# A change to a kernel

A Trainium2 kernel in raw Bass. Each change is traced through the code before it is run; then its result is given, and at the end why.

## The inputs

From the reference program:

~~~python
kernel_name = 'mk_vit_tower_d1_tok_img2048_r4_6f97e8'
~~~

The reference program's inputs, by name, type and shape:

~~~text
x: float32 [16, 256, 64, 2]
L0_tok_log_dt: float32 [256]
L0_tok_B_ri: float32 [256, 64, 2]
L0_tok_inv_A_real: float32 [256, 64]
L0_tok_A_imag: float32 [256, 64]
L0_attn_wq: float32 [512, 512]
L0_attn_wk: float32 [512, 512]
L0_attn_wv: float32 [512, 512]
L0_attn_wo: float32 [512, 512]
L0_ffn_router_w: float32 [32, 512]
L0_ffn_e_bias: float32 [32]
L0_ffn_W_gate: float32 [32, 512, 256]
L0_ffn_W_up: float32 [32, 512, 256]
L0_ffn_W_down: float32 [32, 256, 512]
L0_ffn_shared_gate: float32 [512, 512]
L0_ffn_shared_up: float32 [512, 512]
L0_ffn_shared_down: float32 [512, 512]
~~~

## The kernel

This version passes the check below. Parts that the changes do not touch are left out, as marked.

~~~python
import numpy as np
import concourse.bass as bass
from concourse import mybir
from contextlib import ExitStack
F32 = mybir.dt.float32
BF16 = mybir.dt.bfloat16
F32R = mybir.dt.float32r
I32 = mybir.dt.int32
U32 = mybir.dt.uint32
ALU = mybir.AluOpType
ACT = mybir.ActivationFunctionType
AX = mybir.AxisListType
P = 128
NB, S, D = 16, 256, 512
T = NB * S
NT = T // P
# ... lines 17 to 21 left out
START = 4
# ... lines 23 to 28 left out
def start(eng, made):
    for s in made:
        eng.sem_inc(s, START)
class Chain:
    def __init__(self, eng, sem):
        self.eng, self.sem, self.base, self.n = eng, sem, 0, 0
# ... lines 35 to 37 left out
    def wait(self):
        self.eng.wait_ge(self.sem, self.base + self.n + START)
# ... lines 40 to 42 left out
    def enter(self, i, per):
        self.outer, self.per = self.base + self.n, per
        self.base, self.n = self.outer + i * per, 0
    def leave(self, trips):
        assert self.n == self.per, (self.n, self.per)
        self.base, self.n = self.outer + self.per * trips, 0
def state_space(nc, c_in, params, h_dram):
    with ExitStack() as ctx:
        sb = lambda name, shape, dt=F32: ctx.enter_context(nc.sbuf_tensor(name, shape, dt))
# ... lines 52 to 76 left out
        def _(sp):
            start(sp, made)
            sp.dma_start(prm[:, :, :], params[:, :, :]).then_inc(prm_in, 16)
            with sp.Fori(0, NCHUNK // 2) as i:
                for u in range(2):
                    sp.wait_ge(c_free[u], i + START)
                    sp.dma_start(cin[:, u], c_in[:, bass.ds(i * (2 * JG) + u * JG, JG), :, :]).then_inc(c_loaded[u], 16)
        @block.scalar
        def _(act):
# ... lines 86 to 88 left out
            with act.Fori(0, NCHUNK // 2) as i:
                for u in range(2):
# ... lines 91 to 96 left out
                    for h2 in range(2):
                        for a in range(NHI):
                            p0 = h2 * 64 + a * NB
                            j0 = i * (2 * JG) + u * JG
                            dst = h_dram.rearrange("(c j e) d -> e c j d", c=NB, e=2)[
                                h2, :, bass.ds(j0, JG), a * LO:(a + 1) * LO]
# ... lines 103 to 106 left out
        def _(dve):
# ... lines 108 to 163 left out
            with dve.Fori(0, NCHUNK // 2) as i:
                ch.enter(i, 2 * 39)
                for u in range(2):
                    js = bass.ds(i * (2 * JG) + u * JG, JG)
# ... lines 168 to 174 left out
                    dve.sem_inc(c_free[u], 1)
# ... lines 176 to 181 left out
                    dve.sem_inc(qw_ready[u], 1)
                ch.leave(NCHUNK // 2)
        @block.tensor
        def _(pe):
            with pe.Fori(0, NCHUNK // 2) as i:
                for u in range(2):
                    pe.wait_ge(qw_ready[u], i + 1 + START)
                    pe.wait_ge(kout_ready[u], i * 4 + START)
                    pe.sem_inc(pe_turns, 1)
# ... lines 191 to 203 left out
def layernorm_stats(nc, ctx, name):
    sb = lambda n, shape: ctx.enter_context(nc.sbuf_tensor(name + n, shape, F32))
    return sb("_stat", [P, NT, 6]), sb("_mv", [P, NT, 2]), sb("_rstd", [P, NT])
def attention(nc, res, h_dram, wqkvo, rope_tab, ident_in, identb_in, mask_in, headmask_in):
    with ExitStack() as ctx:
        sb = lambda name, shape, dt=F32: ctx.enter_context(nc.sbuf_tensor(name, shape, dt))
# ... lines 210 to 267 left out
        def turns(eng, body, enter=None, leave=None):
            body(Turn("first", -1))
            with eng.Fori(0, LOOP) as i:
                if enter:
                    enter(i)
                body(Turn("loop", i))
# ... lines 274 to 287 left out
        def _(pool):
            def body(t):
                if t.projects():
# ... lines 291 to 295 left out
                    pool.sem_inc(pool_pace, 1)
# ... lines 297 to 344 left out
        def _(dve):
# ... lines 346 to 351 left out
            for k in range(NT):
# ... lines 353 to 356 left out
            for k in range(NT):
                ch.did(v.bn_aggr(mv[:, k, :], stat[:, k, :]))
            ch.wait()
            dve.sem_inc(rstd_ready, 1)
# ... lines 361 to 363 left out
            dve.sem_inc(setup, 1)
            def body(t):
                G = lambda g: t.b * NG + g
                B1 = t.b + 1
                for g in range(NG):
                    if t.attends():
# ... lines 370 to 375 left out
                        if g == 0:
                            for u in range(2):
                                n, before = t.pj(f"O{u}")
                                dve.wait_ge(pj_full[n], before + 1 + START)
                                slot = res[:, bass.ds(t.b * 2 + u, 1), :] if t.kind == "loop" else res[:, t.b * 2 + u:t.b * 2 + u + 1, :]
                                v.tensor_tensor(slot, pj[n][:, :].unsqueeze(1), slot, ALU.add).then_inc(pj_free[n], 1)
                    if g == 0 and t.projects():
                        for u in range(2):
                            k = B1 * 2 + u
                            at = (lambda a: a[:, bass.ds(k, 1)]) if t.kind == "loop" else (lambda a: a[:, k:k + 1])
                            src = res[:, bass.ds(k + 2, 1), :] if t.kind == "loop" else res[:, k + 2:k + 3, :]
# ... lines 387 to 424 left out
            with dve.Fori(0, LOOP) as i:
                ch.enter(i, NG * (3 + 1) + 4 * 3)
                body(Turn("loop", i))
# ... lines 428 to 498 left out
                            last = nc.tensor.transpose(pta[:, h, :], p0[:, h, :], ident[:])
                        last.then_inc(pta_full, 1)
                        pe.wait_ge(p_ready, G(g) * 2 + 2 + START)
                        pe.wait_ge(ptb_free, G(g) + START)
                        for h in range(GH):
                            last = nc.tensor.transpose(ptb[:, h, :], p1[:, h, 0:P], ident[:])
                        last.then_inc(ptb_full, 1)
                        pe.wait_ge(pta_free, G(g) * 2 + 1 + START)
                        for h in range(GH):
                            last = nc.tensor.transpose(pta[:, h, :], p1[:, h, P:S], ident[:])
                        last.then_inc(pta_full, 1)
                        if g == 0:
                            pe.wait_ge(vcur_ready, t.b + 1 + START)
                        pe.wait_ge(ptb_free, G(g) + 1 + START)
                        pe.wait_ge(oT_ready, G(g) + START)
                        for k in range(2):
                            if k == 1:
                                pe.wait_ge(pta_free, G(g) * 2 + 2 + START)
                            for h in range(GH):
                                rows = slice(32 * h, 32 * h + 32)
                                head = slice((g * GH + h) * DH, (g * GH + h + 1) * DH)
                                src = pt1[:, h, :] if k else pt0[:, h, :]
                                cols = slice(P, S) if k else slice(0, S)
                                mm(od[rows, 0, cols], vcur[:, k, head], src, start=(k == 0), stop=(k == 1), skip_group_check=True)
                                last = mm(od[rows, 1, cols], ones[:], src, start=False, stop=(k == 1), skip_group_check=True)
                        last.then_inc(od_full, 1)
            turns(pe, body)
            pe.wait_ge(oT_ready, NB * NG + START)
            n, before = Turn("last", NB - 1).pj("O0")
            for u in range(2):
                pe.wait_ge(pj_free[u], before + 1 + START)
                out_proj(u, u)
NE, NGRP, GE = 32, 8, 4
TOPG, TOPK = 3, 4
CAP = -(-5 * T // (4 * NE))
HALF = CAP // 2
DI = 256
ROUTE_SCALE = 2.5
PER_BLOCK = 82
FAR = 1 << 20
def feed_forward(nc, res, rw_in, bias_in, ident_in, tri_in, ones_in, iota_in, shared_w, xn_dram, table, out):
    TQ = 4
    TB = TQ * P
    NBLK = T // TB
    with ExitStack() as ctx:
        sb = lambda name, shape, dt=F32: ctx.enter_context(nc.sbuf_tensor(name, shape, dt))
        sem, made = semaphores(nc, ctx)
        rw = sb("rw", [P, NG, NE])
        rwh = sb("rwh", [P, NG, NE], F32R)
        rwl = sb("rwl", [P, NG, NE], F32R)
        bias = sb("bias", [P, NE])
        ident = sb("ident2", [P, P])
        tri = sb("tri", [P, P], BF16)
        ones = sb("ones2", [P, P], BF16)
        iota = sb("iota", [P, 3, NE])
        w = sb("w_shared", [P, 3, NG, D])
        wh = sb("wh_shared", [P, 3, NG, D], F32R)
        wl = sb("wl_shared", [P, 3, NG, D], F32R)
        stat, mv = sb("stat2", [P, TQ, 6]), sb("mv2", [P, TQ, 2])
        vare, half, rstd = sb("vare2", [P, TQ]), sb("half2", [P, TQ]), sb("rstd2", [P, TQ])
        xn = sb("xn2", [P, TQ, D])
        xh = sb("xh2", [P, NG, TB], F32R)
        xl = sb("xl2", [P, NG, TB], F32R)
        lgT = sb("lgT", [NE, TB])
        score = sb("score", [P, TQ, NE])
        sc = sb("sc", [P, TQ, NE])
        ga = sb("ga", [P, 4, TQ * NGRP])
        gs = sb("gs", [P, TQ, NGRP])
        gpick = sb("gpick", [P, 2, TQ, NGRP])
        gmask = sb("gmask", [P, TQ, NGRP])
        gcand = sb("gcand", [P, TQ, NGRP])
        best = sb("best", [P, 2, TQ])
        cand = sb("cand", [P, 2, TQ, NE])
        oh = sb("oh", [P, TOPK, TQ, NE])
        picked = sb("picked", [P, TQ, TOPK, NE])
        chosenb = sb("chosenb", [P, TQ, NE], BF16)
        place = sb("place", [P, TQ, NE])
        carry = sb("carry", [P, NE])
        wsel = sb("wsel", [P, TQ, TOPK])
        wsum = sb("wsum", [P, TQ])
# ... lines 579 to 585 stand in the diff
        hh = sb("hh", [P, NG, TB], F32R)
        hl = sb("hl", [P, NG, TB], F32R)
        ys = sb("ys", [P, 2, D])
        bank = lambda name, shape: ctx.enter_context(nc.psum_tensor(name, shape, F32))
        tp = [bank("tp0", [P, TB]), bank("tp1", [P, TB])]
        pg = [bank(f"pg{u}", [P, TB]) for u in range(2)]
        pu = [bank(f"pu{u}", [P, TB]) for u in range(2)]
        py = [bank(f"py{u}", [P, D]) for u in range(2)]
        two = lambda name: [sem(f"{name}{u}") for u in range(2)]
        small_in, w_in, w_split, chain = sem("small_in"), [sem(f"w_in{k}") for k in range(3)], sem("w_split"), sem("ffn_dve")
        wh_done, pool_set, empty_out = sem("wh_done"), sem("pool_set"), sem("empty_out")
        mv_ready, rstd_ready, xn_ready, xn_stored = sem("mv_ready"), sem("rstd_ready"), sem("xn2_ready"), sem("xn2_stored")
        tp_full, tp_free, xh_ready = two("tp_full"), two("tp_free"), sem("xh_ready")
        lgT_ready, score_ready, chosen_ready = sem("lgT_ready"), sem("score_ready"), sem("chosen_ready")
        gu_full, sg_ready, h_ready, hf_ready, hh_ready = two("gu_full"), two("sg_ready"), sem("h_ready"), two("hf_ready"), sem("hh_ready")
        py_full, py_free, ys_free = two("py_full"), two("py_free"), two("ys_free")
        slots_ready, scattered, out_stored = sem("slots_ready"), sem("scattered"), sem("out_stored")
        pace_p, pace_a = sem("ffn_pool_pace"), sem("ffn_act_pace")
        slots_out = ctx.enter_context(nc.semaphore("slots_out"))
        block = ctx.enter_context(nc.Block())
        def turns(eng, body, enter=None, leave=None):
            body("first", -1)
            with eng.Fori(0, NBLK - 1) as i:
                if enter:
                    enter(i)
                body("loop", i)
                if leave:
                    leave()
            body("last", NBLK - 1)
        def tp_use(name, n):
            if name == "count":
                return 0, n * 4 + 3
            k = ["x0", "x1", "x2", "x3", "lg", "lt"].index(name)
            return k % 2, (n * 4 if k % 2 == 0 else n * 3) + k // 2
        @block.sync
        def _(sp):
            start(sp, made)
            for dst, src in ((ident, ident_in), (rw, rw_in), (bias, bias_in), (tri, tri_in), (ones, ones_in), (iota, iota_in)):
                sp.dma_start(dst[:], src[:]).then_inc(small_in, 16)
            for k in range(3):
                sp.dma_start(w[:, k], shared_w[:, k]).then_inc(w_in[k], 16)
            sp.wait_ge(pool_set, 2 + START)
            sp.dma_start(table.rearrange("(p s) c -> p (s c)", p=P), empty[:]).then_inc(empty_out, 16)
            xrows = xn_dram.rearrange("(t p) d -> p t d", p=P)
            rows = out.rearrange("(t p) d -> p t d", p=P)
            def body(kind, n):
                if kind != "last":
                    sp.wait_ge(xn_ready, (n + 1) * TQ + TQ + START)
                    dst = xrows[:, bass.ds(n * TQ + TQ, TQ), :] if kind == "loop" else xrows[:, 0:TQ, :]
                    sp.dma_start(dst, xn[:]).then_inc(xn_stored, 16)
                if kind != "first":
                    for u in range(2):
                        sp.wait_ge(ys_free[u], n * 2 + 2 + START)
                    at = bass.ds(n * TQ, TQ) if kind == "loop" else slice(n * TQ, n * TQ + TQ)
                    src = bass.ds(n * TQ + 2, TQ) if kind == "loop" else slice(n * TQ + 2, n * TQ + 2 + TQ)
                    sp.dma_start(rows[:, at, :], res[:, src, :]).then_inc(out_stored, 16)
            turns(sp, body)
            sp.wait_ge(xn_stored, 16 * NBLK + START)
            sp.wait_ge(out_stored, 16 * NBLK + START)
            sp.wait_ge(empty_out, 16 + START)
        @block.gpsimd
        def _(pool):
            g = nc.gpsimd
            ev = empty[:].rearrange("p (s c) -> p s c", c=2)
# ... lines 650 to 689 stand in the diff
            mm = nc.tensor.matmul
            def exact(dst, terms):
                parts = [(a[x], b[y]) for a, b in terms for x, y in ((0, 0), (0, 1), (1, 0))]
                for m, (a, b) in enumerate(parts):
                    last = mm(dst, a, b, start=(m == 0), stop=(m == len(parts) - 1))
                return last
            def prepare(n):
                pe.wait_ge(xn_ready, n * TQ + TQ + START)
                for c in range(NG):
                    b, before = tp_use(f"x{c}", n)
                    pe.wait_ge(tp_free[b], before + START)
                    for q in range(TQ):
                        last = nc.tensor.transpose(tp[b][:, q * P:(q + 1) * P], xn[:, q, c * P:(c + 1) * P], ident[:])
                    last.then_inc(tp_full[b], 1)
            def logits(n):
                b, before = tp_use("lg", n)
                pe.wait_ge(tp_free[b], before + START)
                pe.wait_ge(tp_free[1], tp_use("x3", n)[1] + 1 + START)
                exact(tp[b][0:NE, :], [((rwh[:, c, :], rwl[:, c, :]), (xh[:, c, :], xl[:, c, :])) for c in range(NG)]
                      ).then_inc(tp_full[b], 1)
            def scores(n):
                b, before = tp_use("lt", n)
                pe.wait_ge(tp_free[b], before + START)
                pe.wait_ge(lgT_ready, n + 1 + START)
                for q in range(TQ):
                    last = nc.tensor.transpose(tp[b][:, q * NE:(q + 1) * NE], lgT[:, q * P:(q + 1) * P], ident[0:NE, 0:NE])
                last.then_inc(tp_full[b], 1)
            def count(n):
                b, before = tp_use("count", n)
                pe.wait_ge(chosen_ready, n + 1 + START)
                pe.wait_ge(tp_free[b], before + START)
                cnt = tp[b][:, 0:(TQ + 1) * NE].rearrange("p (q e) -> p q e", e=NE)
                for q in range(TQ):
                    mm(cnt[:, TQ, :], ones[:], chosenb[:, q, :], start=(q == 0), stop=(q == TQ - 1))
                mm(cnt[:, 0:TQ, :], tri[:], chosenb[:], start=True, stop=False, skip_group_check=True)
                for q in range(TQ - 1):
                    src = chosenb[:, q:q + 1, :].to_broadcast([P, TQ - 1 - q, NE])
                    last = mm(cnt[:, q + 1:TQ, :], ones[:], src, start=False, stop=(q == TQ - 2), skip_group_check=True)
                last.then_inc(tp_full[b], 1)
            def body(kind, n):
                if kind == "first":
                    prepare(0)
                    pe.wait_ge(w_split, 1 + START)
                    logits(0)
                    scores(0)
                    return
                for f in range(NG):
                    u = f % 2
                    pe.wait_ge(hf_ready[u], n * 2 + f // 2 + START)
                    if kind == "loop" and f == 0 or kind == "last":
                        pe.wait_ge(w_split, 4 + START)
                    for dst, k in ((pg, 0), (pu, 1)):
                        cols = slice(f * P, (f + 1) * P)
# ... lines 743 to 760 stand in the diff
            pe.wait_ge(small_in, 96 + START)
            turns(pe, body)
        @block.scalar
        def _(act):
            A = nc.scalar.activation
            act.wait_ge(small_in, 96 + START)
            A(rwh[:], rw[:], ACT.Copy).then_inc(wh_done, 1)
            def split_high(k):
                act.wait_ge(w_in[k], 16 + START)
                A(wh[:, k], w[:, k], ACT.Copy).then_inc(wh_done, 1)
            def prepare(n):
                for c in range(NG):
                    b, before = tp_use(f"x{c}", n)
                    act.wait_ge(tp_full[b], before + 1 + START)
                    A(xh[:, c, :], tp[b][:], ACT.Copy).then_inc(xh_ready, 1)
            def scores(n):
                b, before = tp_use("lg", n)
                act.wait_ge(tp_full[b], before + 1 + START)
                A(lgT[:], tp[b][0:NE, :], ACT.Copy).then_inc(lgT_ready, 1)
                act.wait_ge(lgT_ready, n + 1 + START)
                act.sem_inc(tp_free[b], 1)
                b, before = tp_use("lt", n)
                act.wait_ge(tp_full[b], before + 1 + START)
                A(score[:].rearrange("p q e -> p (q e)"), tp[b][:, 0:TQ * NE], ACT.Sigmoid).then_inc(score_ready, 1)
                act.wait_ge(score_ready, n + 1 + START)
                act.sem_inc(tp_free[b], 1)
            def body(kind, n):
                if kind == "first":
                    prepare(0)
                    for k in range(3):
                        split_high(k)
                    scores(0)
                    return
                for f in range(NG):
                    u = f % 2
                    act.wait_ge(hf_ready[u], n * 2 + f // 2 + START)
                    act.wait_ge(gu_full[u], n * 2 + (f // 2 + 1) + START)
                    A(sg[:, u], pg[u][:], ACT.Silu).then_inc(sg_ready[u], 1)
                    act.wait_ge(hf_ready[u], n * 2 + (f // 2 + 1) + START)
# ... lines 800 to 806 stand in the diff
                    A(ys[:, u], py[u][:], ACT.Copy).then_inc(py_free[u], 1)
                if kind == "loop":
                    scores(n + 1)
            turns(act, body)
        @block.vector
        def _(dve):
            v = nc.vector
            ch = Chain(dve, chain)
            TT = lambda o, a, b, op: ch.did(v.tensor_tensor(o, a, b, op))
            along = lambda a, m: a.unsqueeze(2).to_broadcast([P, TQ, m])
            row = lambda k, m: iota[:, k:k + 1, 0:m].to_broadcast([P, TQ, m])
            def statistics(kind, n):
                for q in range(TQ):
                    at = bass.ds(n * TQ + (TQ + q + 2), 1) if kind == "loop" else slice(q + 2, q + 3)
                    ch.did(v.bn_stats(stat[:, q, :], res[:, at, :]))
                ch.wait()
                for q in range(TQ):
                    ch.did(v.bn_aggr(mv[:, q, :], stat[:, q, :]))
                ch.wait()
                v.tensor_scalar(vare[:], mv[:, :, 1], 1e-5, None, ALU.add).then_inc(mv_ready, 1)
            def normalise(kind, n):
                dve.wait_ge(xn_stored, (n + 1) * 16 + START)
                dve.wait_ge(tp_full[1], tp_use("x3", n)[1] + 1 + START) if kind == "loop" else None
                dve.wait_ge(rstd_ready, n + 2 + START)
                for q in range(TQ):
                    at = bass.ds(n * TQ + (TQ + q + 2), 1) if kind == "loop" else slice(q + 2, q + 3)
                    v.tensor_scalar(xn[:, q:q + 1, :], res[:, at, :], mv[:, q, 0:1], rstd[:, q:q + 1],
                                    ALU.subtract, ALU.mult).then_inc(xn_ready, 1)
            def lower_x(n):
                for c in range(NG):
                    b, before = tp_use(f"x{c}", n)
                    dve.wait_ge(xh_ready, n * NG + (c + 1) + START)
                    v.tensor_tensor(xl[:, c, :], tp[b][:], xh[:, c, :].bitcast(F32), ALU.subtract).then_inc(tp_free[b], 1)
            def first_best(cand_, best_, pick, values, k, m):
                ch.step(v.tensor_reduce(best_, values, AX.X, ALU.max))
                ch.step(v.tensor_tensor(cand_, values, along(best_, m), ALU.is_equal))
                ch.step(v.tensor_tensor(cand_, cand_, row(k, m), ALU.mult))
                ch.step(v.tensor_reduce(best_, cand_, AX.X, ALU.min))
                ch.step(v.tensor_tensor(pick, row(k, m), along(best_, m), ALU.is_equal))
            four = sc[:].rearrange("p t (g m) -> p (t g) m", m=GE)
            def pick_groups(n):
                dve.wait_ge(score_ready, n + 1 + START)
                ch.step(v.tensor_tensor(sc[:], score[:], bias[:, :].unsqueeze(1).to_broadcast([P, TQ, NE]), ALU.add))
                TT(ga[:, 0], four[:, :, 0], four[:, :, 1], ALU.max)
                TT(ga[:, 1], four[:, :, 2], four[:, :, 3], ALU.max)
                TT(ga[:, 2], four[:, :, 0], four[:, :, 1], ALU.add)
                TT(ga[:, 3], four[:, :, 2], four[:, :, 3], ALU.add)
                ch.wait()
                gsf = gs[:].rearrange("p t g -> p (t g)")
                TT(gsf, ga[:, 0], ga[:, 1], ALU.add)
                TT(ga[:, 2], ga[:, 2], ga[:, 3], ALU.max)
                ch.wait()
                ch.step(v.tensor_tensor(gsf, gsf, ga[:, 2], ALU.max))
                for k in range(TOPG):
                    pick = gpick[:, k % 2] if k else gmask[:]
                    first_best(gcand[:], best[:, k % 2], pick, gs[:], 1, NGRP)
                    ch.did(v.scalar_tensor_tensor(gs[:], pick, -1e30, gs[:], ALU.mult, ALU.add))
                    if k:
                        TT(gmask[:], gmask[:], pick, ALU.add)
                    ch.wait()
                ch.step(v.tensor_tensor(four, four, gmask[:].rearrange("p t g -> p (t g)").unsqueeze(2).to_broadcast(
                    [P, TQ * NGRP, GE]), ALU.mult))
            def pick_expert(k):
                ch.wait()
                first_best(cand[:, k % 2], best[:, k % 2], oh[:, k], sc[:], 0, NE)
                ch.did(v.scalar_tensor_tensor(sc[:], oh[:, k], -1e30, sc[:], ALU.mult, ALU.add))
                TT(picked[:, :, k, :], oh[:, k], score[:], ALU.mult)
            def weigh(n):
                ch.wait()
                TT(cand[:, 0], oh[:, 0], oh[:, 1], ALU.add)
                TT(cand[:, 1], oh[:, 2], oh[:, 3], ALU.add)
                ch.wait()
                ch.did(v.tensor_reduce(wsel[:], picked[:], AX.X, ALU.add))
                v.tensor_tensor(chosenb[:], cand[:, 0], cand[:, 1], ALU.add).then_inc(chosen_ready, 1)
                ch.wait()
# ... lines 882 to 888 stand in the diff
                b, before = tp_use("count", n)
                dve.wait_ge(tp_full[b], before + 1 + START)
                cnt = tp[b][:, 0:(TQ + 1) * NE].rearrange("p (q e) -> p q e", e=NE)
                ch.step(v.tensor_tensor(place[:], cnt[:, 0:TQ], carry[:].unsqueeze(1).to_broadcast([P, TQ, NE]), ALU.add))
                v.tensor_tensor(carry[:], cnt[:, TQ], carry[:], ALU.add).then_inc(tp_free[b], 1)
                ch.did(v.tensor_scalar(cand[:, 0], place[:], float(CAP), float(FAR), ALU.is_ge, ALU.mult))
                ch.step(v.tensor_tensor(place[:], place[:], row(2, NE), ALU.add))
                ch.step(v.tensor_tensor(place[:], place[:], cand[:, 0], ALU.add))
                for k in range(TOPK):
                    TT(picked[:, :, k, :], oh[:, k], place[:], ALU.mult)
                ch.wait()
                ch.step(v.tensor_reduce(slotf[:], picked[:], AX.X, ALU.add))
                v.tensor_copy(slots[:], slotf[:]).then_inc(slots_ready, 1)
            def hidden(n, f):
                u = f % 2
                dve.wait_ge(sg_ready[u], n * 2 + (f // 2 + 1) + START)
                v.tensor_tensor(hf[:, u], pu[u][:], sg[:, u], ALU.mult).then_inc(hf_ready[u], 1)
            def lower_h(n, f):
                dve.wait_ge(hh_ready, n * NG + (f + 1) + START)
                v.tensor_tensor(hl[:, f], hf[:, f % 2], hh[:, f].bitcast(F32), ALU.subtract).then_inc(h_ready, 1)
            def body(kind, n):
                if kind == "first":
                    statistics(kind, n)
                    normalise(kind, n)
                    dve.wait_ge(small_in, 96 + START)
                    dve.wait_ge(wh_done, 1 + START)
                    v.tensor_tensor(rwl[:], rw[:], rwh[:].bitcast(F32), ALU.subtract).then_inc(w_split, 1)
                    lower_x(0)
                    for k in range(3):
                        dve.wait_ge(wh_done, k + 2 + START)
                        v.tensor_tensor(wl[:, k], w[:, k], wh[:, k].bitcast(F32), ALU.subtract).then_inc(w_split, 1)
                    return
                hidden(n, 0)
                if kind == "loop":
                    statistics(kind, n)
# ... lines 924 to 944 stand in the diff
                ch.enter(i, PER_BLOCK)
                body("loop", i)
                ch.leave(NBLK - 1)
            body("last", NBLK - 1)
def experts(nc, gate_in, up_in, down_in, ident_in, xn_dram, table, out):
    NI = DI // P
    R = 4
    with ExitStack() as ctx:
        sb = lambda name, shape, dt=F32: ctx.enter_context(nc.sbuf_tensor(name, shape, dt))
        sem, made = semaphores(nc, ctx)
        ident = sb("ident4", [P, P])
        wg = sb("wg", [P, R, NG, DI])
        wu = sb("wu", [P, R, NG, DI])
        wd = sb("wd", [P, R, NI, D])
        wdh = sb("wdh", [P, 2, NI, D], F32R)
        wdl = sb("wdl", [P, 2, NI, D], F32R)
        tab = sb("tab", [2 * NE, HALF, 2])
        tokens = sb("tokens", [HALF, 2 * NE], I32)
        weight = sb("weight", [HALF, 2 * NE])
        xtok = sb("xtok", [HALF, R, 2], I32)
        ytok = sb("ytok", [HALF, R, 2], I32)
        xg = sb("xg", [HALF, R, 2, D])
        xT = sb("xTe", [P, 2, NG, CAP])
        sg = sb("sge", [P, 2, NI, CAP])
        hf = sb("hfe", [P, 2, NI, CAP])
        hh = sb("hhe", [P, 2, NI, CAP], F32R)
        hl = sb("hle", [P, 2, NI, CAP], F32R)
        y = sb("y", [HALF, R, 2, D])
        bank = lambda name, shape: ctx.enter_context(nc.psum_tensor(name, shape, F32))
        px = [bank(f"px{k}", [P, 2, CAP]) for k in range(2)]
        pg = [bank(f"peg{k}", [P, NI, CAP]) for k in range(2)]
        pu = [bank(f"peu{k}", [P, NI, CAP]) for k in range(2)]
        py = [bank(f"pey{k}", [P, D]) for k in range(2)]
        ident_loaded, cleared = sem("ident_loaded"), sem("cleared")
        tab_loaded, tab_turned, tab_ready = sem("tab_loaded"), sem("tab_turned"), sem("tab_ready")
        gu_loaded, d_loaded = [[sem(f"{name}{k}") for k in range(R)] for name in ("gu_loaded", "d_loaded")]
        x_full, xT_ready, gu_full, sg_ready = sem("x_full"), sem("xT_ready"), sem("egu_full"), sem("esg_ready")
        hf_ready, hh_ready, h_ready = sem("ehf_ready"), sem("ehh_ready"), sem("eh_ready")
        wdh_ready, wd_ready = sem("wdh_ready"), sem("wd_ready")
        y_full, y_ready, y_done = sem("ey_full"), sem("ey_ready"), sem("ey_done")
        x_loaded, y_added = [[ctx.enter_context(nc.semaphore(f"{name}{k}")) for k in range(R)]
                             for name in ("x_loaded", "y_added")]
        xpicked, ypicked = sem("xpicked"), sem("ypicked")
        pace = sem("expert_pace")
        block = ctx.enter_context(nc.Block())
        class Expert:
            def __init__(self, i, c):
                self.i, self.c, self.n = i, c, i * R + c
                self.slot, self.turn = c % R, i + c // R
                self.half = c % 2
            def ahead(self, k):
                return Expert(self.i, self.c + k)
            def columns(self):
                return bass.ds(self.i * (2 * R) + 2 * self.c, 2)
        def each(eng, body, first, last):
            turns = (last - first) // R
            with eng.Fori(0, turns) as i:
                for k in range(R):
                    body(Expert(i, first + k))
            for c in range(first + turns * R, last):
                body(Expert(0, c))
        @block.sync
        def _(sp):
            start(sp, made)
            sp.dma_start(tab[:], table.rearrange("(g s) c -> g s c", s=HALF)).then_inc(tab_loaded, 16)
            sp.dma_start(ident[:], ident_in[:]).then_inc(ident_loaded, 16)
            def load(e):
                k, at = e.slot, bass.ds(e.n, 1)
                sp.wait_ge(gu_full, e.n - R + 1 + START)
                sp.dma_start(wg[:, k:k + 1], gate_in[:, at]).then_inc(gu_loaded[k], 16)
                sp.dma_start(wu[:, k:k + 1], up_in[:, at]).then_inc(gu_loaded[k], 16)
                sp.wait_ge(wd_ready, e.n - R + 1 + START)
                sp.dma_start(wd[:, k:k + 1], down_in[:, at]).then_inc(d_loaded[k], 16)
            each(sp, load, 0, NE)
        @block.gpsimd
        def _(pool):
            g = nc.gpsimd
            pool.wait_ge(cleared, 1 + START)
            pool.wait_ge(tab_ready, 2 + START)
            def gather(e):
                k = e.slot
                pool.wait_ge(x_full, e.n - R + 1 + START)
                pool.sem_inc(pace, 1)
                g.tensor_copy(xtok[:, k], tokens[:, e.columns()]).then_inc(xpicked, 1)
                pool.wait_ge(xpicked, e.n + 1 + START)
                pool.sem_inc(pace, 1)
                for h in range(2):
                    g.indirect_dma_start(xg[:, k, h, :], None, xn_dram[:, :],
                                         bass.IndirectOffsetOnAxis(xtok[:, k, h:h + 1].bitcast(U32), 0),
                                         bounds_check=T - 1, oob_is_err=False).then_inc(x_loaded[k], 16)
            def add(e, first=False):
                k = e.slot
                if not first:
                    last = e.ahead(-1)
                    pool.wait_ge(y_added[last.slot], last.turn * 32 + 32)
                    pool.sem_inc(y_done, 1)
                pool.wait_ge(y_ready, e.n + 1 + START)
                pool.sem_inc(pace, 1)
                g.tensor_copy(ytok[:, k], tokens[:, e.columns()]).then_inc(ypicked, 1)
                pool.wait_ge(ypicked, e.n + 1 + START)
                pool.sem_inc(pace, 1)
                for h in range(2):
                    g.indirect_dma_start(out[:, :], bass.IndirectOffsetOnAxis(ytok[:, k, h:h + 1].bitcast(U32), 0),
                                         y[:, k, h, :], None, bounds_check=T - 1, oob_is_err=False,
# ... lines 1049 to 1112 left out
        def _(act):
# ... lines 1114 to 1124 left out
            def scale(e):
                act.wait_ge(y_done, e.n - R + 1 + START)
                act.wait_ge(y_full, e.n + 1 + START)
                act.sem_inc(pace, 1)
                for h in range(2):
                    last = A(y[:, e.slot, h, :], py[h][0:HALF, :], ACT.Copy,
                             scale=weight[:, bass.ds(e.i * (2 * R) + (2 * e.c + h), 1)])
# ... lines 1132 to 1168 left out
def build(nc, c_in, params, wqkvo, rope_tab, ident_in, identb_in, mask_in, headmask_in, rw_in, bias_in,
# ... lines 1170 to 1172 left out
    table = nc.dram_tensor("slot_table", (NE * CAP, 2), F32, kind="Internal").ap()
    state_space(nc, c_in, params, h_dram)
    with ExitStack() as ctx:
        sb = lambda name, shape, dt=F32: ctx.enter_context(nc.sbuf_tensor(name, shape, dt))
        res = sb("res", [P, 2 + NT, D])
        attention(nc, res, h_dram, wqkvo, rope_tab, ident_in, identb_in, mask_in, headmask_in)
        feed_forward(nc, res, rw_in, bias_in, ident_in, tri_in, ones_in, iota_in, shared_w, xn_dram, table, out)
    experts(nc, gate_in, up_in, down_in, ident_in, xn_dram, table, out)
def kernel(x, L0_tok_log_dt, L0_tok_B_ri, L0_tok_inv_A_real, L0_tok_A_imag, L0_attn_wq, L0_attn_wk, L0_attn_wv,
# ... lines 1182 to 1214 left out
    iota = np.broadcast_to(np.stack([e - NE, e - NGRP, e * CAP]), (P, 3, NE))
    ins = {
        "c_in": c_in, "params": params, "wqkvo": wqkvo, "rope": rope, "ident": ident, "identb": ident.astype(bf),
        "mask": mask, "headmask": headmask, "rw": rw, "ebias": ebias, "tri": tri, "ones": np.ones((P, P), bf),
        "iota": iota, "shared_w": shared_w, "gate": experts_lay(L0_ffn_W_gate), "up": experts_lay(L0_ffn_W_up),
# ... lines 1220 to 1231 left out
~~~

## The check

Each version is built for the chip and then run in the instruction-level simulator with its race detector on. The run must end, and the outputs must be finite and agree with the reference within bounds. A version can fail by a data race, a semaphore race, a deadlock, NaN or inf, wrong values, a read of memory that it has not written, or a refusal by the build. The simulator fills memory that was never written with NaN and refuses most reads of bytes that still belong to an earlier tile.

## Change 1, to the kernel above

~~~diff
--- before.py
+++ after.py
@@ -579,7 +579,7 @@
         slotf = sb("slotf", [P, TQ, TOPK])
         slots = sb("slots", [P, TQ, TOPK], I32)
         tw = sb("tw", [P, TQ, TOPK, 2])
-        tok = sb("tok", [P, NT], I32)
+        tok = sb("tok", [P, NT + TQ], I32)
         empty = sb("empty", [P, 2 * NE * CAP // P])
         sg = sb("sg", [P, 2, TB])
         hf = sb("hf", [P, 2, TB])
@@ -650,40 +650,40 @@
             g.memset(ev[:, :, 0], float(FAR)).then_inc(pool_set, 1)
             g.memset(ev[:, :, 1], 0.0).then_inc(pool_set, 1)
             g.memset(half[:], -0.5).then_inc(pool_set, 1)
-            g.iota(tok[:], [[P, NT]], base=0, channel_multiplier=1).then_inc(pool_set, 1)
-            pool.wait_ge(pool_set, 4 + START)
+            g.memset(slots[:], FAR).then_inc(pool_set, 1)
+            g.memset(tw[:], 0.0).then_inc(pool_set, 1)
+            g.iota(tok[:], [[P, NT + TQ]], base=-TB, channel_multiplier=1).then_inc(pool_set, 1)
+            pool.wait_ge(pool_set, 6 + START)
+            def scatter(kind, n, tks, before):
+                pool.wait_ge(slots_ready, n + 1 + START)
+                if kind == "loop":
+                    pool.sem_inc(pace_p, 1)
+                for k in range(TOPK):
+                    g.tensor_copy(tw[:, :, k, 0], tks).then_inc(pool_set, 1)
+                pool.wait_ge(pool_set, 6 + TOPK + before * TOPK + START)
+                pool.wait_ge(empty_out, 16 + START)
+                for q in range(TQ):
+                    for k in range(TOPK):
+                        g.indirect_dma_start(
+                            table[:, :], bass.IndirectOffsetOnAxis(slots[:, q, k:k + 1].bitcast(U32), 0),
+                            tw[:, q, k, :], None, bounds_check=NE * CAP - 1, oob_is_err=False).then_inc(slots_out, 16)
+                pool.wait_ge(slots_out, before * (16 * TQ * TOPK) + 16 * TQ * TOPK)
+                pool.sem_inc(scattered, 1)
             def body(kind, n):
                 if kind != "last":
                     pool.wait_ge(mv_ready, n + 2 + START)
                     pool.sem_inc(pace_p, 1)
                     g.tensor_tensor(rstd[:], vare[:], half[:], ALU.pow).then_inc(rstd_ready, 1)
                 if kind != "first":
+                    scatter(kind, n - 1, tok[:, bass.ds(n * TQ, TQ)] if kind == "loop" else tok[:, n * TQ:n * TQ + TQ], n)
                     for q in range(TQ):
                         u = q % 2
                         pool.wait_ge(py_free[u], n * 2 + (q // 2 + 1) + START)
                         pool.sem_inc(pace_p, 1)
                         at = bass.ds(n * TQ + (q + 2), 1) if kind == "loop" else slice(n * TQ + q + 2, n * TQ + q + 3)
                         g.tensor_tensor(res[:, at, :], ys[:, u:u + 1, :], res[:, at, :], ALU.add).then_inc(ys_free[u], 1)
-                    pool.wait_ge(slots_ready, n + 1 + START)
-                    if n is NBLK - 1 or kind == "loop":
-                        pool.sem_inc(pace_p, 1)
-                    tks = tok[:, bass.ds(n * TQ, TQ)] if kind == "loop" else tok[:, n * TQ:n * TQ + TQ]
-                    for k in range(TOPK):
-                        g.tensor_copy(tw[:, :, k, 0], tks).then_inc(pool_set, 1)
-                    pool.wait_ge(pool_set, 4 + TOPK + n * TOPK + START)
-                    if kind == "loop":
-                        pool.sem_inc(pace_p, 1)
-                    else:
-                        pool.wait_ge(empty_out, 16 + START)
-                    if kind == "loop":
-                        pool.wait_ge(empty_out, 16 + START)
-                    for q in range(TQ):
-                        for k in range(TOPK):
-                            g.indirect_dma_start(
-                                table[:, :], bass.IndirectOffsetOnAxis(slots[:, q, k:k + 1].bitcast(U32), 0),
-                                tw[:, q, k, :], None, bounds_check=NE * CAP - 1, oob_is_err=False).then_inc(slots_out, 16)
-                    pool.wait_ge(slots_out, n * (16 * TQ * TOPK) + 16 * TQ * TOPK)
-                    pool.sem_inc(scattered, 1)
+                if kind == "last":
+                    scatter(kind, n, tok[:, NT:NT + TQ], NBLK)
             turns(pool, body)
         @block.tensor
         def _(pe):
@@ -743,18 +743,18 @@
                         last = exact(dst[u][:], [((wh[:, k, c, cols], wl[:, k, c, cols]), (xh[:, c, :], xl[:, c, :]))
                                                  for c in range(NG)])
                     last.then_inc(gu_full[u], 1)
+                if kind == "loop":
+                    prepare(n + 1)
                 pe.wait_ge(h_ready, n * NG + NG + START)
                 for q in range(TQ):
                     u = q % 2
-                    if q == 1:
+                    if q == 3:
                         count(n)
-                        if kind == "loop":
-                            prepare(n + 1)
                     pe.wait_ge(py_free[u], n * 2 + q // 2 + START)
                     cols = slice(q * P, (q + 1) * P)
                     exact(py[u][:], [((hh[:, f, cols], hl[:, f, cols]), (wh[:, 2, f, :], wl[:, 2, f, :])) for f in range(NG)]
                           ).then_inc(py_full[u], 1)
-                    if kind == "loop" and q == 2:
+                    if kind == "loop" and q == 1:
                         logits(n + 1)
                 if kind == "loop":
                     scores(n + 1)
@@ -800,7 +800,7 @@
                     A(hh[:, f], hf[:, u], ACT.Copy).then_inc(hh_ready, 1)
                 for q in range(TQ):
                     u = q % 2
-                    if q == 1 and kind == "loop":
+                    if q == 0 and kind == "loop":
                         prepare(n + 1)
                     act.wait_ge(ys_free[u], n * 2 + q // 2 + START)
                     act.wait_ge(py_full[u], n * 2 + (q // 2 + 1) + START)
@@ -882,7 +882,7 @@
                 ch.step(v.tensor_reduce(wsum[:], wsel[:], AX.X, ALU.add))
                 ch.step(v.tensor_scalar(wsum[:], wsum[:], 1e-20, None, ALU.add))
                 ch.step(v.reciprocal(wsum[:], wsum[:]))
-                dve.wait_ge(scattered, n + START)
+                dve.wait_ge(scattered, n + 1 + START)
                 ch.step(v.tensor_tensor(wsel[:], wsel[:], wsum[:].unsqueeze(2).to_broadcast([P, TQ, TOPK]), ALU.mult))
                 ch.did(v.tensor_scalar(tw[:, :, :, 1], wsel[:], ROUTE_SCALE, None, ALU.mult))
             def give_slots(n):
@@ -924,21 +924,21 @@
                 pick_groups(n)
                 lower_h(n, 0)
                 hidden(n, 1)
+                if kind == "loop":
+                    normalise(kind, n)
                 pick_expert(0)
-                pick_expert(1)
                 lower_h(n, 1)
                 hidden(n, 2)
-                if kind == "loop":
-                    normalise(kind, n)
+                pick_expert(1)
                 pick_expert(2)
-                pick_expert(3)
                 lower_h(n, 2)
                 hidden(n, 3)
-                weigh(n)
                 lower_h(n, 3)
-                give_slots(n)
                 if kind == "loop":
                     lower_x(n + 1)
+                pick_expert(3)
+                weigh(n)
+                give_slots(n)
             ch.did(v.memset(carry[:], 0.0))
             body("first", -1)
             with dve.Fori(0, NBLK - 1) as i:
~~~

### Trace

1. The diff, hunk by hunk.
 - `tok` grows from NT = 32 to NT + TQ = 36 int32 columns, 16 bytes per partition more.
 - Pool setup: memsets of `slots` and `tw` are added, the `iota` base becomes -TB, and the `pool_set` base goes from 4 to 6.
 - Pool body: the scatter moves into `scatter(kind, n, tks, before)`. It is called for block n - 1 before the residual adds, and once more at the end. It touches `slots_ready`, `pool_set`, `empty_out`, `slots_out`, `scattered`, `pace_p`.
 - PE body: `prepare(n + 1)` goes before the down projection, `count(n)` to q == 3, `logits(n + 1)` to q == 1. It touches banks `tp0` and `tp1`, with `tp_full` and `tp_free`.
 - Scalar: `prepare(n + 1)` moves from q == 1 to q == 0.
 - Vector `weigh`: the wait on `scattered` goes from n to n + 1.
 - Vector body: `normalise`, `pick_expert`, `weigh`, `give_slots` and `lower_x` are reordered.

2. Token indices. Column j of `tok` holds -512 + 128j + p. Here TB = 512 and NBLK = 8. At n = 0 the columns 0..3 hold -512..-1, which belong to no block. At n = 1 the columns 4..7 hold 0..511, block 0. At n = 7 the columns 28..31 hold block 6, and the closing call uses columns 32..35, starting at -512 + 4096 = 3584, block 7. The indices agree.

3. Does the dummy scatter at n = 0 write the table? `g.memset(slots[:], FAR)` puts 1048576 in every slot, and the DMA carries `bounds_check=NE * CAP - 1, oob_is_err=False`. CAP is 160, so the bound is 5119 and every row is out of bounds. `tw` is filled by `g.memset(tw[:], 0.0)`, then its column 0 by the copies, and `pool.wait_ge(pool_set, 6 + START)` stands between. The bytes are written before they are read, and nothing lands.

4. Scatter counts. The calls use before = 0..7 and then 8. `pool_set` waits for 6 + 4 + 4·before: 10, 14, ..., 42, which matches four copies per call after six setup increments. `slots_out` waits for 256·(before + 1), up to 2304, with 16 DMAs of 16 each. Both counts hold.

5. Can the vector engine overwrite `slots` or `tw` during a scatter? `weigh(n)` has `dve.wait_ge(scattered, n + 1 + START)` ahead of the write to `tw[:, :, :, 1]`, and `give_slots(n)` follows it. At n = 0 this needs one `scattered` increment, from the dummy call; at n = 7 it needs eight, from the call with before = 7. Each stands behind the full `slots_out` wait. The scatter of block n - 1 needs `slots_ready` at n, which `give_slots(n - 1)` gives. Closed, as long as the pool reaches the call: it waits on `mv_ready` n + 2 first, and `statistics` comes before `weigh` on the vector engine.

6. The removed pace increment. In the loop, `pool.wait_ge(pool_set, ...)` is now followed by the `empty_out` wait, without a `sem_inc(pace_p, 1)`. The purpose of the pace semaphore is not stated by the printed lines; the data order is still carried by both waits.

7. `tp` bank turns on PE. `tp_use` is printed in full and no hunk alters it. For bank 0 it gives x0 → 4n, x2 → 4n + 1, lg → 4n + 2, count → 4n + 3. For bank 1 it gives x1 → 3n, x3 → 3n + 1, lt → 3n + 2. Each user waits with `pe.wait_ge(tp_free[b], before + START)`, so bank 0 must go round as x0, x2, lg, count, then x0 of the next block. The new PE order in the loop is `prepare(n + 1)`, `logits(n + 1)` after q == 1, then `count(n)` at q == 3. Does x0 of block n + 1 now wait on the release by a count that PE has yet to issue?

8. First loop trip, n = 0. In the first body PE runs `prepare(0)`, `logits(0)`, `scores(0)`. Increments of `tp_free[0]`: `lower_x(0)` frees x0 and x2, giving 2; the scalar `scores(0)` frees lg by `act.sem_inc(tp_free[b], 1)`, giving 3. PE then runs the gate and up products for f = 0..3 and enters `prepare(1)`. `tp_use("x0", 1)` gives bank 0 and before = 4, so the wait is for 4 + START. The value stands at 3 + START.

9. Who could give the fourth increment?
 - `give_slots(0)` gives it with `v.tensor_tensor(carry[:], cnt[:, TQ], ...).then_inc(tp_free[b], 1)`, but it waits first on `tp_full[0]` at 3 + 1 + START, which only `count(0)` supplies.
 - `count(0)` sits later on the same PE queue, behind the blocked wait.
 - `lower_x(1)` needs `xh_ready` above 4, so the scalar `prepare(1)`, which needs `tp_full[0]` at 5 + START from the same blocked `prepare(1)`.
 - The scalar `scores(1)` comes after that `prepare(1)`.
 No other printed line increments `tp_free[0]`, and every line of this function that touches it is printed or in the diff.

10. Might START hide the gap? `start` adds 4 to each listed semaphore once, and every wait on a listed semaphore adds the same START, so the deficit of one stays. In the old order `count(n)` stood at q == 1 directly before `prepare(n + 1)`, so the fourth release could arrive; the moved code loses that.

11. Remaining places. The scalar `prepare(n + 1)` at q == 0 merely follows PE's order. On the vector engine `lower_x(n + 1)` now precedes `give_slots(n)`, so it too would wait for a PE that waits for `give_slots(n)`: the same cycle from the other side. The move of `normalise` keeps its waits on `xn_stored`, `tp_full[1]` and `rstd_ready`. The number of chain steps per block is unchanged, since calls were only moved, so PER_BLOCK = 82 still fits.

12. Forecast. The scatter rework holds by its waits. The PE reorder conflicts with the unchanged turn numbers of bank `tp0`: in the first loop trip PE stops at x0 of block 1 for a release that depends on its own later `count(0)`. This happens on every schedule, and no earlier race or unwritten read was found. A hang is expected.

Verdict before the run: it deadlocks (chance of passing: 3 in 100).

### Result

The version deadlocked.

~~~text
DeadlockException: Deadlock detected!
simulate(): machine quiescent with 15 timeline(s) still parked — deadlock:
  Core 0: ACT waits for PE, PE waits for DVE, DVE waits for ACT.
  The program has branches, so an instruction said to be still to come may never run.
  Core 0: ACT is stuck at I-3055 (Activation, kernel.py:775): tp_full0 (Sem152) is 7 and must be >= 9. PE I-2699 (Matmult, kernel.py:702) would add 1, but comes 3 instructions after I-2696, where PE is stuck; 4 more instructions would add to it.
  Core 0: PE is stuck at I-2696 (Matmult, kernel.py:702): tp_free0 (Sem154) is 7 and must be >= 8. DVE I-3445 (TensorTensor, kernel.py:839) would add 1, but DVE is stuck at it; 4 more instructions would add to it.
  Core 0: DVE is stuck at I-3445 (TensorTensor, kernel.py:839): xh_ready (Sem156) is 8 and must be >= 9
~~~

## Trying a fix

Steps 7 to 10 found it: the message's tp_free0 at 7 against 8 at I-2696 is START plus three against x0's four. ACT's tp_full0 and DVE's xh_ready waits hang behind that. tp_use must number the order that PE now issues.

~~~diff
--- before.py
+++ after.py
@@ -614,8 +614,11 @@
             body("last", NBLK - 1)
         def tp_use(name, n):
+            looped = not isinstance(n, int)
             if name == "count":
-                return 0, n * 4 + 3
+                return 1, n * 4 + (5 if looped else 3)
             k = ["x0", "x1", "x2", "x3", "lg", "lt"].index(name)
-            return k % 2, (n * 4 if k % 2 == 0 else n * 3) + k // 2
+            if k % 2 == 0:
+                return 0, n * 3 + k // 2
+            return 1, n * 4 + k // 2 - (1 if looped and k < 5 else 0)
         @block.sync
         def _(sp):
~~~

Bank 0 cycles x0, x2, lg; bank 1 cycles x1, x3, count, lt. Keeping count behind lg would deadlock: ACT frees lg after q == 3, which follows count. The final count needs 3 + 7 * 4 = 31 releases. At loop n = 0 normalise's x3 wait is one low, but lower_x(0) already orders that read. The main risk is isinstance misclassifying a loop value; the traced order otherwise closes. Chance of passing: 88 in 100.

The patched version passed the check.

The run passes: with the turns of both banks renumbered, PE keeps the changed order and the cycle is gone. The patch cures the fault and undoes no line of the change. On `tp1`, lt of block n + 1 now waits for `give_slots(n)` to release count. Before the change it came after that release too, since x0 of block n + 1, earlier on PE, waited for it on `tp0`. The forecast's deadlock with count behind lg was not run, and the patched version was not run on a chip.

## Why change 1 failed

The rule is in the code: a counted wait can never be met if every increment that could still bring it to its count depends on work queued behind it. Turn numbers on a shared bank therefore have to follow the order in which PE issues the uses. Before the change `count(n)` stood directly before `prepare(n + 1)`, which is the order that `tp_use` numbers.

A chip would hang too: these are the program's own semaphore waits.

The trace in hindsight. The forecast was right, and steps 7 to 9 decided it. The message also shows DVE held at `lower_x(1)`, the other side named in step 11.

One clause of step 9 is too strong: `tp_full[0]` is only a count, so the transposes of x0 of block 1, which stand earlier on PE than `count(0)`, would also bring it to 3 + 1 + START. They are behind the blocked wait as well, so the conclusion stands.

Step 11 did not follow lg's release, still inside ACT's `scores(n + 1)` after all four q turns. Had count been renumbered behind lg on `tp0`, with the code otherwise as it stands, ACT would wait at q == 3 for a `py_full` that PE gives only after count (not run). The patched version avoids this by taking count to `tp1`. Step 6 left the purpose of the pace increments open; the patched version leaves out the ones that the change removed and passes, as it keeps the scatter rework of steps 2 to 5.

To carry over. When work on one shared buffer, such as a PSUM bank, is reordered and its waits count releases by a fixed turn number, recompute every user's turn for the first, loop and last trips. Then check that no release it now awaits depends, on any engine, on work queued behind that wait.
